# A change to a kernel

A Trainium2 kernel in raw Bass. Each change is traced through the code before it is run; then its result is given, and at the end why.

## The inputs

From the reference program:

~~~python
kernel_name = 'mk_xattn_seq_d1_seqx_r4_9cd3ae'
~~~

The reference program's inputs, by name, type and shape:

~~~text
x: float32 [8, 256, 512]
ctx_2048: float32 [8, 256, 512]
mask_BxS2_bf1: bool [8, 256]
L0_xattn_ln1_w: float32 [512]
L0_xattn_ln1_b: float32 [512]
L0_xattn_q_w: float32 [512, 512]
L0_xattn_q_b: float32 [512]
L0_xattn_k_w: float32 [512, 512]
L0_xattn_k_b: float32 [512]
L0_xattn_v_w: float32 [512, 512]
L0_xattn_v_b: float32 [512]
L0_xattn_cproj_w: float32 [512, 512]
L0_xattn_cproj_b: float32 [512]
L0_xattn_ln2_w: float32 [512]
L0_xattn_ln2_b: float32 [512]
L0_xattn_fc_w: float32 [512, 2048]
L0_xattn_fc_b: float32 [2048]
L0_xattn_proj_w: float32 [2048, 512]
L0_xattn_proj_b: float32 [512]
~~~

## The kernel

This version passes the check below. Parts that the changes do not touch are left out, as marked.

~~~python
import numpy as np
import concourse.bass as bass
from concourse import mybir
from contextlib import ExitStack
fp32 = mybir.dt.float32
fp32r = mybir.dt.float32r
bf16 = mybir.dt.bfloat16
fp16 = mybir.dt.float16
u8 = mybir.dt.uint8
ALU = mybir.AluOpType
ACT = mybir.ActivationFunctionType
AX = mybir.AxisListType
def xattn_kernel(nc, x, ctx_in, mask, ln1_w, ln1_b, q_w, q_b, k_w, k_b, v_w, v_b, c_w, c_b,
                 ln2_w, ln2_b, fc_w, fc_b, proj_w, proj_b, out):
    B, LQ, D = x.shape
# ... lines 16 to 20 left out
    TT = LQ // P
# ... lines 22 to 39 left out
    with ctx:
# ... lines 41 to 79 left out
        att = sb("att", [P, TT, D], fp32, A4)
# ... lines 81 to 135 left out
        psum = ctx.enter_context(nc.psum_tensor("psum", [P, 8, 512], fp32))
        ST, MX, PV, MS = 0, 2, 4, 6
# ... lines 138 to 140 left out
        def product_banks(F):
            return [psum[:, n, 0:HW] for n in (6, 7, 2, 3)]
        def plain_bank(F, i):
            return psum[:, ((2, 3) if F % 2 == 0 else (0, 1) if F == 1 else (6, 7))[i], :]
        def spare_bank(F):
            return psum[:, 7 if F >= PAIRS else 6 if F % 2 else 2, :]
# ... lines 147 to 160 left out
        names = """x_loaded ctx_loaded ln1_loaded qkb_loaded small_loaded mlp_columns_loaded mask_stored out_stored
# ... lines 162 to 169 left out
            s_made fc_mm fc_hi_done fc_lo_done proj_hi_done proj_lo_done y_tr y_affine y_normed t_made y_hi_done y_lo_done
# ... lines 171 to 173 left out
            pb_loaded pb_added out_added y_stats y_mv y_var y_rstd""".split()
        s = {n: ctx.enter_context(nc.semaphore(n)) for n in names}
        wqk_loaded = [[ctx.enter_context(nc.semaphore(f"w{n}_loaded{c}")) for c in range(NG)] for n in "qk"]
        wv_loaded = [ctx.enter_context(nc.semaphore(f"wv_loaded{h}")) for h in range(2)]
        fc_loaded = [ctx.enter_context(nc.semaphore(f"fc_loaded{q}")) for q in range(2)]
        proj_loaded = [ctx.enter_context(nc.semaphore(f"proj_loaded{r}")) for r in range(3)]
        stack_filled = [s["stack_filled0"], s["stack_filled1"]]
        SMALL = 2 * 16
        FILLS = (4 + 1) * 16
        def wait(eng, sem, value):
            if not isinstance(value, int) or value > 0:
                eng.wait_ge(s[sem] if isinstance(sem, str) else sem, value)
        def batch(b):
            return not isinstance(b, int) or 0 <= b < B
        def group(G):
            return not isinstance(G, int) or 0 <= G < GROUPS
        USES = [("qk", 3, 3), ("ctx", 0, 1), ("m", 1, 1), ("ctx", 1, 1), ("c", 1, -2),
                ("qk", 0, 4), ("att", 0, -1), ("m", 2, 2), ("att", 1, -1), ("qk", 1, 5),
                ("v", 0, 1), ("m", 3, 3), ("v", 1, 1), ("qk", 2, 6), ("m", 0, 4),
                ("c", 0, -1), ("x", 0, 2), ("x", 1, 2)]
        BEGIN = [("ctx", 0, 0), ("ctx", 1, 0), ("x", 0, 0), ("x", 1, 0), ("qk", 0, 0),
                ("qk", 1, 1), ("v", 0, 0), ("v", 1, 0), ("qk", 2, 2), ("m", 0, 0),
                ("x", 0, 1), ("x", 1, 1), ("qk", 3, 3), ("ctx", 0, 1), ("ctx", 1, 1),
                ("m", 1, 1), ("qk", 0, 4), ("v", 0, 1), ("m", 2, 2), ("qk", 1, 5),
                ("v", 1, 1), ("m", 3, 3), ("qk", 2, 6), ("m", 0, 4), ("x", 0, 2),
                ("x", 1, 2), ("qk", 3, 7), ("ctx", 0, 2), ("m", 1, 5), ("ctx", 1, 2),
                ("att", 0, 0), ("qk", 0, 8), ("att", 1, 0), ("m", 2, 6), ("qk", 1, 9),
                ("v", 0, 2), ("m", 3, 7), ("v", 1, 2), ("qk", 2, 10), ("m", 0, 8),
                ("c", 0, 0), ("x", 0, 3), ("x", 1, 3)]
        END = [("qk", 3, 27), ("ctx", 0, 7), ("m", 1, 25), ("ctx", 1, 7), ("c", 1, 4),
                ("qk", 0, 28), ("att", 0, 5), ("m", 2, 26), ("att", 1, 5), ("qk", 1, 29),
# ... lines 205 to 211 stand in the diff
        WARM = {("MX", 1, 0): 12, ("MX", 2, 0): 5, ("ST", 30, 0): 20, ("ST", 31, 0): 18, ("V", 31, 0): 20,
                ("attT", 0, 0): 11, ("begin", 0, 0): 36, ("mT", 0, 0): 19}
        def p_slot(g, u):
            return (g % 2) * 2 + u if u < 2 else 2 + u
        def emptied(it, kind, n, off):
            if kind in ("qk", "m"):
                G = it * NG + off
                if not group(G):
                    return None
                return ("qk_lo_done", (G + 1) * 2) if kind == "qk" else ("mrow_ready", G + 1)
            b = it + off
            if kind == "y":
                return ("y_affine", (off + 1) * KT)
            if kind == "sc":
                return ("totals_taken", 1)
            if not batch(b):
                return None
            return {"v": ("v_added", b * 2 + (n + 1)), "att": ("att_lo_done", b * 2 + (n + 1)),
                    "c": ("hidden_added", b * 2 + (n + 1)), "x": (("x_affine_act", "x_affine_dve")[n], b * 2 + 2),
                    "ctx": ("ctx_lo_done", b * 2 + (n + 1))}[kind]
        def parity(kind, n):
            return {"y": n, "sc": 1}[kind] if kind in ("y", "sc") else [u[:2] for u in USES].index((kind, n)) % 2
        def absolute(it, kind, n, off):
            return isinstance(it, int) and (kind, n, it * NG + off if kind in ("qk", "m") else it + off)
        def place(it, kind, n, off):
            return ELSEWHERE.get(absolute(it, kind, n, off), MS + parity(kind, n))
        def in_bank(it, kind, n, off):
            return psum[:, place(it, kind, n, off), :]
        def bank_of(it, kind, n, off):
            key = absolute(it, kind, n, off)
            at = place(it, kind, n, off)
            if key:
                table = BEGIN if key in BEGIN else END
                ahead = [(0, u) for u in table[:table.index(key)]]
                if table is END:
                    ahead = [(B - 3, u) for u in USES] + ahead
            else:
                k = USES.index((kind, n, off))
                ahead = [(it - 1, u) for u in USES] + [(it, u) for u in USES[:k]]
            same = [(i, u) for i, u in ahead if place(i, *u) == at]
            if same:
                wait(nc.tensor, *emptied(same[-1][0], *same[-1][1]))
            return psum[:, at, :]
# ... lines 255 to 276 left out
        def _(sp):
# ... lines 278 to 387 left out
            def load_fc(m):
# ... lines 389 to 392 left out
                wait(sp, "fc_lo_done", m - 1)
# ... lines 394 to 451 left out
        def _(pool):
# ... lines 453 to 498 left out
            def normalise(it, off, t):
                b = it + off
                if batch(b):
                    pool.wait_ge(s["pv_taken"], (b + 1) * 16)
                    a = att[:, t, :].rearrange("p (h d) -> p h d", h=H)
# ... lines 504 to 605 left out
        def _(act):
# ... lines 607 to 623 left out
            def exps(it, off, u):
# ... lines 625 to 636 left out
                act.activation(p32[:, u % 2, :], psum[:, ST + kc, :], ACT.Exp, bias=maskbias[:, kc:kc + 1], scale=SCALE32)
                wait(act, "pv_mm", (G - 1 if u < 2 else G) * 2)
                act.activation(p_hi[:, p_slot(off, u), :], psum[:, ST + kc, :], ACT.Exp, bias=maskbias[:, kc:kc + 1],
# ... lines 640 to 676 left out
            def attention_hi(it, off, j):
                b = it + off
                if batch(b):
                    wait(act, "c_proj", b * 2)
                    act.wait_ge(s["att_tr"], b * 2 + (j + 1))
                    act.activation(att_t[:, 0, 2 * j:2 * j + 2, :], in_bank(it, "att", j, off).rearrange("p (k q) -> p k q", k=2),
# ... lines 683 to 740 left out
                maxima_out(it, 3)
                exps(it, 2, 2)
                second_part(it, q, 1, 0)
                exps(it, 2, 3)
                square_piece(it, 1)
                qk_high(it, 6)
                first_part(it, q, 1, 1)
                exps(it, 3, 0)
                maxima_out(it, 4)
                exps(it, 3, 1)
                affine_x(it, 2)
                exps(it, 3, 2)
                second_part(it, q, 1, 1)
                exps(it, 3, 3)
                mask_columns(it, 1)
            def affine(c, j, t, bank):
                if j == 0:
                    act.wait_ge(s["mlp_columns_loaded"], 3 * 16)
                    act.wait_ge(s["x_lo_done"], B)
                    act.wait_ge(s["qk_stored"], GROUPS * 16)
                act.wait_ge(s["y_tr"], j + 1)
                wait(act, "y_lo_done", y_splits(c))
                for k in range(KT):
                    act.activation(y_t[:, k, t * P:(t + 1) * P], bank[:, k * P:(k + 1) * P], ACT.Identity,
                                   scale=cols[:, LN2W + k:LN2W + k + 1],
                                   bias=cols[:, LN2B + k:LN2B + k + 1]).then_inc(s["y_affine"], 1)
            def square_columns():
                act.wait_ge(s["mlp_columns_loaded"], 3 * 16)
                for n, at in enumerate((LN2W, LN2B)):
                    act.activation(column_squares[:, n * KT:(n + 1) * KT], cols[:, at:at + KT], ACT.Square,
                                   accum_out=column_sums[:, n:n + 1]).then_inc(s["columns_squared"], 1)
                act.activation(proj_sums[:, 0:FT], cols[:, FCB:FCB + FT], ACT.Square,
                               accum_out=fcb_sum).then_inc(s["columns_squared"], 1)
            def fc_high(m):
                p = m % PAIRS
                if m < PAIRS:
                    if p == 3:
                        act.wait_ge(s["p_lo_done"], GROUPS * 4 - 2)
                        act.wait_ge(s["last_lo_done"], 2)
                    if p >= 3:
                        act.wait_ge(s["pv_mm"], GROUPS * 2)
                    if p >= 6:
                        act.wait_ge(s["c_proj"], B * 2)
                        act.wait_ge(s["cb_added"], B * 2)
                        act.wait_ge(s["v_added"], B * 2)
                    act.wait_ge(fc_loaded[m % 2], (m // 2 + 1) * 48)
                    act.activation(w_fc_hi[p][:, A11:A21 + 1, :], fc_raw[m % 2][:, :, :], ACT.Copy,
                                   scale=scales[:, 0:1]).then_inc(s["fc_hi_done"], 1)
                else:
                    act.wait_ge(s["fc_mm"], (p + 1) * 2)
                    act.wait_ge(s["s_made"], (p + 1) * 4)
                    act.activation(w_fc_hi[p][:, S1:S4 + 1, :], fc_s[:, :, :], ACT.Copy,
                                   scale=scales[:, 0:1]).then_inc(s["fc_hi_done"], 1)
            def proj_high(F):
                act.wait_ge(proj_loaded[F % 3], (F // 3 + 1) * 32)
                if F >= PAIRS:
                    act.wait_ge(s["second_made"], 1)
                for i in range(2):
                    tile = ring(F, i)
                    raw = w_proj_raw[tile][:, 1, :]
                    if F < PAIRS:
                        act.activation(w_proj_raw[tile][:, 0, :], raw, ACT.Square,
                                       accum_out=proj_sums[:, F * 2 + i:F * 2 + i + 1]).then_inc(s["proj_squared"], 1)
                        act.wait_ge(s["proj_squared"], F * 2 + i + 1)
                        act.activation(w_proj[tile][:, 0, :], raw, ACT.Copy).then_inc(s["proj_hi_done"], 1)
                    else:
                        act.activation(w_proj16[tile][:, 0, :], raw, ACT.Copy, scale=second_scales[:, 0:1])
                        act.activation(raw, raw, ACT.Copy, scale=second_scales[:, 0:1]).then_inc(s["proj_hi_done"], 1)
            def y0_high(k):
                if k == 0:
                    act.wait_ge(s["y_affine"], CH * KT)
                    act.wait_ge(s["scales_made"], 1)
                    act.wait_ge(s["qk_proj"], GROUPS)
                    act.wait_ge(s["v_proj"], B * 2)
                act.activation(y0_hi[:, k, :], y_t[:, k, :], ACT.Copy, scale=scales[:, 1:2]).then_inc(s["y_hi_done"], 1)
# ... lines 816 to 861 left out
            def begin():
                q_weights_hi(0); k_weights_hi(0); context_hi(0, 0, 0); context_hi(0, 0, 1); affine_x(0, 0); v_weights_hi(0)
                k_weights_hi(1); q_weights_hi(1); x_hi(0, 0); k_weights_hi(2)
                qk_high(0, 0); v_weights_hi(1); q_weights_hi(2)
                qk_high(0, 1); q_weights_hi(3); k_weights_hi(3); first_part(0, 0, 0, 0)
                qk_high(0, 2); c_weights_hi(); maxima_out(0, 0); affine_x(0, 1)
                qk_high(0, 3); context_hi(0, 1, 0); x_hi(0, 1); first_part(0, 0, 0, 1); mask_columns(0, 0); context_hi(0, 1, 1)
                exps(0, 0, 0); exps(0, 0, 1); second_part(0, 0, 0, 0); second_part(0, 0, 0, 1); maxima_out(0, 1); exps(0, 0, 2)
                qk_high(0, 4); exps(0, 0, 3); maxima_out(0, 2); exps(0, 1, 0); first_part(0, 0, 1, 0); exps(0, 1, 1)
                qk_high(0, 5); exps(0, 1, 2); exps(0, 1, 3); exps(0, 2, 0); exps(0, 2, 1); maxima_out(0, 3); exps(0, 2, 2)
                exps(0, 2, 3); first_part(0, 0, 1, 1)
                qk_high(0, 6); maxima_out(0, 4); exps(0, 3, 0); exps(0, 3, 1); affine_x(0, 2); exps(0, 3, 2); exps(0, 3, 3)
                second_part(0, 0, 1, 0); mask_columns(0, 1)
                qk_high(0, 7); exps(0, 4, 0); context_hi(0, 2, 0); x_hi(0, 2); maxima_out(0, 5); exps(0, 4, 1); context_hi(0, 2, 1)
                second_part(0, 0, 1, 1); exps(0, 4, 2); exps(0, 4, 3); attention_hi(0, 0, 0)
                qk_high(0, 8); exps(0, 5, 0); exps(0, 5, 1); maxima_out(0, 6); attention_hi(0, 0, 1); exps(0, 5, 2); exps(0, 5, 3)
                qk_high(0, 9); exps(0, 6, 0); exps(0, 6, 1); exps(0, 6, 2); maxima_out(0, 7); first_part(0, 0, 2, 0)
                first_part(0, 0, 2, 1); exps(0, 6, 3)
                qk_high(0, 10); maxima_out(0, 8); second_part(0, 0, 2, 0); exps(0, 7, 0); exps(0, 7, 1); affine_x(0, 3); exps(0, 7, 2)
                exps(0, 7, 3); second_part(0, 0, 2, 1); mask_columns(0, 2)
            def end():
                qk_high(0, 27); exps(0, 24, 0); context_hi(0, 7, 0); x_hi(0, 7); maxima_out(0, 25); exps(0, 24, 1); context_hi(0, 7, 1)
                exps(0, 24, 2); exps(0, 24, 3)
                qk_high(0, 28); attention_hi(0, 5, 0); exps(0, 25, 0); maxima_out(0, 26); exps(0, 25, 1); attention_hi(0, 5, 1)
                exps(0, 25, 2); square_columns()
                qk_high(0, 29); exps(0, 25, 3); exps(0, 26, 0); exps(0, 26, 1); maxima_out(0, 27); exps(0, 26, 2)
                qk_high(0, 30); exps(0, 26, 3); exps(0, 27, 0); exps(0, 27, 1); maxima_out(0, 28); first_part(0, 0, 7, 0)
                first_part(0, 0, 7, 1); exps(0, 27, 2); exps(0, 27, 3); second_part(0, 0, 7, 0)
                qk_high(0, 31); mask_columns(0, 7); second_part(0, 0, 7, 1); exps(0, 28, 0); exps(0, 28, 1); maxima_out(0, 29)
                exps(0, 28, 2); exps(0, 28, 3); exps(0, 29, 0); attention_hi(0, 6, 0); exps(0, 29, 1); maxima_out(0, 30); exps(0, 29, 2)
# ... lines 892 to 898 stand in the diff
                for p in range(PAIRS):
                    F = c * PAIRS + p
                    n = F + 1
                    if n < CHUNKS * PAIRS:
                        if n >= PAIRS:
                            copy_p1(n)
                        if n != PAIRS:
                            proj_high(n)
                        if n + 2 < PAIRS:
                            fc_high(n + 2)
                        gelus(n)
                        h_high(n)
                        if n == PAIRS:
                            fc_high(n + 2)
                            proj_high(n)
                    if c < CHUNKS - 1 and p in turning(c):
                        t = turning(c).index(p)
                        affine(c + 1, (c + 1) * CH + t, t, spare_bank(F))
                    if PAIRS <= n + 2 < PREPARED and n != PAIRS:
                        fc_high(n + 2)
                    if c < CHUNKS - 1 and p == turning(c)[1] + 1:
                        y_high(c + 1, B11)
                        y_high(c + 1, B21)
                    if c < CHUNKS - 1 and p == turning(c)[3] + 1:
                        y_high(c + 1, B22)
                        y_high(c + 1, T1)
                    if c < CHUNKS - 1 and p == turning(c)[3] + 2:
                        y_high(c + 1, T2)
                        y_high(c + 1, T3)
                        y_high(c + 1, T4)
        @block.vector
        def _(dve):
# ... lines 931 to 950 left out
            def maximum(it, off, h):
# ... lines 952 to 957 left out
                dve.tensor_reduce(out=negm[:, :, h:h + 1], in_=psum[:, MX + h % 2, :].rearrange("p (t k) -> p t k", t=TT),
# ... lines 959 to 987 left out
            def last_low_p(u):
                dve.wait_ge(s["p_hi_done"], (GROUPS - 1) * 4 + u + 1)
                slot = p_slot(GROUPS - 1, u)
                dve.wait_ge(s["pv_mm"], (GROUPS - 2 if u < 2 else GROUPS - 1) * 2)
                dve.tensor_tensor(p_lo[:, slot, :], p32[:, u % 2, :], p_hi[:, slot, :], ALU.subtract).then_inc(s["last_lo_done"], 1)
            def add_hidden(it, off, t):
                b = it + off
                if batch(b):
                    dve.wait_ge(s["c_proj"], b * 2 + (t + 1))
                    dve.wait_ge(s["cb_added"], (b + 1) * 2)
                    h = hidden_tile(b * TT + t)
                    dve.tensor_tensor(h, in_bank(it, "c", t, off), h, ALU.add).then_inc(s["hidden_added"], 1)
# ... lines 1000 to 1070 left out
            def attention_lo(it, off, j):
                b = it + off
                if batch(b):
                    dve.wait_ge(s["att_hi_done"], b * 2 + (j + 1))
                    dve.tensor_tensor(att_t[:, 1, 2 * j:2 * j + 2, :], in_bank(it, "att", j, off).rearrange("p (k q) -> p k q", k=2),
                                      att_t[:, 0, 2 * j:2 * j + 2, :].bitcast(fp32), ALU.subtract).then_inc(s["att_lo_done"], 1)
            def products_out(it, off, t):
                G, g = it * NG + off, off % NG
                if not group(G):
                    return
                if g == 0:
                    wait(dve, "att_tr", (it + off // NG) * 2)
                    dve.wait_ge(s["mask_stored"], 16)
                dve.wait_ge(s["pv_mm"], G * 2 + (t + 1))
                rows = psum[:, PV + t, 0:GH * VW].rearrange("p (h c) -> p h c", c=VW)
                h0 = GH * g
                dve.tensor_reduce(out=att[:, t, h0 * HD:(h0 + GH) * HD].rearrange("p (h d) -> p h d", h=GH),
                                  in_=rows[:, :, 1:VW].rearrange("p h (s d) -> p h d s", s=3),
                                  axis=AX.X, op=ALU.add).then_inc(s["pv_taken"], 1)
                dve.reciprocal(rl[:, t, h0:h0 + GH], rows[:, :, 0]).then_inc(s["pv_taken"], 1)
            def step(it, q):
                low_parts(it, 3)
                context_lo(it, 1, 0)
                products_out(it, -1, 0)
                products_out(it, -1, 1)
# ... lines 1096 to 1102 left out
                add_hidden(it, -2, 1)
# ... lines 1104 to 1108 left out
                products_out(it, 0, 0)
                maximum(it, 3, 2)
                attention_lo(it, -1, 1)
                products_out(it, 0, 1)
# ... lines 1113 to 1117 left out
                products_out(it, 1, 0)
                rest_of_v(it, q, 1, 0)
                products_out(it, 1, 1)
# ... lines 1121 to 1128 left out
                products_out(it, 2, 0)
                products_out(it, 2, 1)
# ... lines 1131 to 1133 left out
                add_hidden(it, -1, 0)
# ... lines 1135 to 1149 left out
            def take_totals():
                dve.wait_ge(s["totals_mm"], 1)
                dve.tensor_scalar(totals[:, :], psum[:, place(0, "sc", 0, 0), 0:2], 2.0 ** -28, 1e-30, ALU.mult,
# ... lines 1153 to 1161 left out
            def first_high(m):
                dve.wait_ge(fc_loaded[m], 48)
                dve.tensor_scalar(w_fc_hi[m][:, A11:A21 + 1, :], fc_raw[m][:, :, :], scales[:, 0:1], None,
                                  ALU.mult).then_inc(s["fc_hi_done"], 1)
            def block_sums(m):
# ... lines 1167 to 1169 left out
                dve.wait_ge(s["fc_lo_done"], m)
# ... lines 1171 to 1176 left out
            def fc_low(m):
                p = m % PAIRS
                blocks = slice(A11, A21 + 1) if m < PAIRS else slice(S1, S4 + 1)
                dve.wait_ge(s["fc_hi_done"], m + 1)
                dve.scalar_tensor_tensor(out=w_fc_lo[p][:, blocks, :], in0=(fc_raw[m % 2] if m < PAIRS else fc_s)[:, :, :],
                                         scalar=scales[:, 0:1], in1=w_fc_hi[p][:, blocks, :], op0=ALU.mult,
                                         op1=ALU.subtract).then_inc(s["fc_lo_done"], 1)
# ... lines 1184 to 1193 left out
            def y0_low(k):
                dve.wait_ge(s["y_hi_done"], k + 1)
                dve.scalar_tensor_tensor(out=y0_lo[:, k, :], in0=y_t[:, k, :], scalar=scales[:, 1:2], in1=y0_hi[:, k, :],
                                         op0=ALU.mult, op1=ALU.subtract).then_inc(s["y_lo_done"], 1)
# ... lines 1198 to 1243 left out
            def second_take():
                dve.wait_ge(s["second_mm"], 1)
                dve.tensor_scalar(second_totals[:, :], psum[:, 3, 0:2], 2.0 ** -28, 1e-30, ALU.mult,
# ... lines 1247 to 1259 left out
            def ln2_stats(j):
                if isinstance(j, int) and j == 0:
                    dve.wait_ge(s["hidden_added"], CH)
                    dve.wait_ge(s["ln_rstd"], B)
                    dve.wait_ge(s["x_normed"], B * 2)
                if isinstance(j, int) and j == CH:
                    dve.wait_ge(s["hidden_added"], B * 2)
                wait(dve, "y_rstd", j)
                wait(dve, "y_normed", j)
                statistics(j, [j], "y_stats", "y_mv", "y_var")
            def ln2_norm(j, t):
                dve.wait_ge(s["y_rstd"], j + 1)
                wait(dve, "y_tr", j - 1)
                if isinstance(j, int) and j == 0:
                    dve.wait_ge(s["ctx_tr"], B * 2)
                dve.tensor_scalar(yn[:, t % 2, :], hidden_tile(j), mv[:, 0, 0:1], rstd[:, 0:1],
                                  ALU.subtract, ALU.mult).then_inc(s["y_normed"], 1)
            def begin():
# ... lines 1278 to 1284 left out
                low_parts(0, 3); context_lo(0, 1, 0); maximum(0, 1, 3); x_lo(0, 1); split_maxima(0, 1); context_lo(0, 1, 1)
                maximum(0, 2, 0); maximum(0, 2, 1); rest_of_v(0, 0, 0, 1); third_part(0, 0, 0, 0); third_part(0, 0, 0, 1)
                maximum(0, 2, 2); maximum(0, 2, 3)
                low_parts(0, 4); split_maxima(0, 2); x_statistics(0, 2); add_values(0, 1, 0); maximum(0, 3, 0); maximum(0, 3, 1)
                products_out(0, 0, 0); maximum(0, 3, 2); maximum(0, 3, 3)
                low_parts(0, 5); split_maxima(0, 3); products_out(0, 0, 1); maximum(0, 4, 0); maximum(0, 4, 1); products_out(0, 1, 0)
                add_values(0, 1, 1); maximum(0, 4, 2); maximum(0, 4, 3); products_out(0, 1, 1); split_maxima(0, 4); normed_x(0, 2)
                low_parts(0, 6); rest_of_v(0, 0, 1, 0); maximum(0, 5, 0); maximum(0, 5, 1); affine_x(0, 2); products_out(0, 2, 0)
                products_out(0, 2, 1); rest_of_v(0, 0, 1, 1); maximum(0, 5, 2); maximum(0, 5, 3)
                low_parts(0, 7); split_maxima(0, 5); products_out(0, 3, 0); products_out(0, 3, 1); context_lo(0, 2, 0); maximum(0, 6, 0)
                third_part(0, 0, 1, 0); x_lo(0, 2); context_lo(0, 2, 1); maximum(0, 6, 1); maximum(0, 6, 2); third_part(0, 0, 1, 1)
                attention_lo(0, 0, 0); maximum(0, 6, 3)
                low_parts(0, 8); split_maxima(0, 6); attention_lo(0, 0, 1); maximum(0, 7, 0); maximum(0, 7, 1); maximum(0, 7, 2)
                low_parts(0, 9); maximum(0, 7, 3); products_out(0, 4, 0); products_out(0, 4, 1); split_maxima(0, 7); add_values(0, 2, 0)
                maximum(0, 8, 0); maximum(0, 8, 1); maximum(0, 8, 2); x_statistics(0, 3); rest_of_v(0, 0, 2, 0); add_values(0, 2, 1)
                products_out(0, 5, 0); maximum(0, 8, 3); split_maxima(0, 8); products_out(0, 5, 1); maximum(0, 9, 0)
                low_parts(0, 10); maximum(0, 9, 1); normed_x(0, 3); products_out(0, 6, 0); add_hidden(0, 0, 0); rest_of_v(0, 0, 2, 1)
                maximum(0, 9, 2); affine_x(0, 3); maximum(0, 9, 3); third_part(0, 0, 2, 0); products_out(0, 6, 1); split_maxima(0, 9)
            def end():
                third_part(0, 0, 6, 1); maximum(0, 26, 0)
                low_parts(0, 27); products_out(0, 23, 0); context_lo(0, 7, 0); maximum(0, 26, 1); x_lo(0, 7); context_lo(0, 7, 1)
                products_out(0, 23, 1); add_hidden(0, 4, 1); maximum(0, 26, 2); ln2_stats(0); maximum(0, 26, 3)
                low_parts(0, 28); split_maxima(0, 26); attention_lo(0, 5, 0); maximum(0, 27, 0); maximum(0, 27, 1)
                products_out(0, 24, 0); products_out(0, 24, 1); ln2_norm(0, 0); attention_lo(0, 5, 1); maximum(0, 27, 2)
                maximum(0, 27, 3); split_maxima(0, 27)
                low_parts(0, 29); add_values(0, 7, 0); products_out(0, 25, 0); maximum(0, 28, 0); maximum(0, 28, 1); maximum(0, 28, 2)
                total_sums(); ln2_stats(1); maximum(0, 28, 3)
                low_parts(0, 30); split_maxima(0, 28); add_values(0, 7, 1); maximum(0, 29, 0); products_out(0, 25, 1); maximum(0, 29, 1)
                maximum(0, 29, 2); maximum(0, 29, 3); take_totals(); rest_of_v(0, 0, 7, 0); products_out(0, 26, 0); products_out(0, 26, 1)
                rest_of_v(0, 0, 7, 1); third_part(0, 0, 7, 0); split_maxima(0, 29); third_part(0, 0, 7, 1)
                low_parts(0, 31); make_scales(); products_out(0, 27, 0); add_hidden(0, 5, 0); products_out(0, 27, 1); maximum(0, 30, 0)
# ... lines 1316 to 1323 stand in the diff
            def add_out(c, t):
                dve.wait_ge(s["acc_ready"], c * CH + t + 1)
                dve.wait_ge(s["pb_added"], c * CH + (t + 1))
                h = hidden_tile(c * CH + t)
                if c == 0:
                    dve.tensor_tensor(h, psum[:, ACC[t], :], h, ALU.add).then_inc(s["out_added"], 1)
                else:
                    if c == 1 and t == 0:
                        dve.wait_ge(s["second_made"], 3)
                    dve.scalar_tensor_tensor(out=h, in0=psum[:, ACC[t], :], scalar=second_gain, in1=h, op0=ALU.mult,
                                             op1=ALU.add).then_inc(s["out_added"], 1)
            for c in range(CHUNKS):
                for p in range(PAIRS):
                    n = c * PAIRS + p + 1
                    if c > 0 and p == 0:
                        for t in range(CH):
                            add_out(c - 1, t)
                    if n == PAIRS - 1:
                        second_sum()
                    if n == PAIRS:
                        second_take()
                    if PAIRS <= n < CHUNKS * PAIRS:
                        post_products(n)
                    if n == PAIRS:
                        second_make()
                    if has_next(c) and p == turning(c)[1] + 2:
                        y_low(c + 1, B11)
                        y_low(c + 1, B21)
                    if PAIRS <= n + 2 < PREPARED:
                        block_sums(n + 2)
                    if has_next(c) and p + 1 in turning(c):
                        ln2_stats((c + 1) * CH + turning(c).index(p + 1))
                    if n < CHUNKS * PAIRS:
                        h_low(n)
                    if has_next(c) and p + 1 in turning(c):
                        ln2_norm((c + 1) * CH + turning(c).index(p + 1), turning(c).index(p + 1))
                    if n + 2 < PREPARED:
                        fc_low(n + 2)
# ... lines 1362 to 1373 left out
        def _(pe):
# ... lines 1375 to 1386 left out
            keep_warm(psum[:, ST, :], "begin", 0, 0)
            pe.wait_ge(s["ident_ready"], 1)
            def transposed_scores(it, off, u):
# ... lines 1390 to 1396 left out
                keep_warm(psum[:, ST + kc, :], "ST", G, u)
                if u == 0:
                    pe.wait_ge(s["m_stored"], (G + 1) * 16)
                for hh in range(2):
                    h = GH * (off % NG) + 2 * (u // 2) + hh
                    ins = nc.tensor.matmul(psum[:, ST + kc, hh * LQ:(hh + 1) * LQ],
# ... lines 1403 to 1405 left out
            def scores(it, off, hh):
# ... lines 1407 to 1411 left out
                keep_warm(psum[:, MX + hh % 2, :], "MX", G, hh)
# ... lines 1413 to 1415 left out
                for t in range(TT):
                    ins = nc.tensor.matmul(psum[:, MX + hh % 2, t * LK:(t + 1) * LK],
# ... lines 1418 to 1425 left out
            def project_k():
                bank = bank_of(0, "qk", 0, 0)
# ... lines 1428 to 1431 left out
            def project_qk(it, off):
# ... lines 1433 to 1437 left out
                bank = in_bank(it, "qk", 0, off) if ahead else bank_of(it, "qk", off % NG, off)
                keep_warm(psum[:, ST, :] if ahead else bank, "qk", G, 0)
# ... lines 1440 to 1448 left out
            def project_v(it, off, t):
                if not batch(it + off):
                    return
                bank = bank_of(it, "v", t, off)
# ... lines 1453 to 1456 left out
            def project_c(it, off, t):
                b = it + off
                if not batch(b):
                    return
                bank = bank_of(it, "c", t, off)
                keep_warm(bank, "c", b, t)
                pe.wait_ge(s["att_lo_done"], (b + 1) * 2)
                wait(pe, "w_lo_pool", KT)
                three_passes(bank, [(att_t[:, 0, k, t * P:(t + 1) * P], att_t[:, 1, k, t * P:(t + 1) * P],
                                     w_att[:, 3, 0, k, :], w_att[:, 3, 1, k, :]) for k in range(KT)]).then_inc(s["c_proj"], 1)
# ... lines 1467 to 1471 left out
            def transpose_ctx(it, off, j):
                b = it + off
                if batch(b):
                    bank = bank_of(it, "ctx", j, off)
# ... lines 1476 to 1478 left out
            def transpose_x(it, off, j):
                b = it + off
                if batch(b):
                    bank = bank_of(it, "x", j, off)
# ... lines 1483 to 1485 left out
            def transpose_att(it, off, j):
                b = it + off
                if batch(b):
                    bank = bank_of(it, "att", j, off)
                    keep_warm(bank, "attT", b, j)
                    pe.wait_ge(s["att_normed"], (b + 1) * 2)
                    turn(bank, lambda i, t: att[:, t, (2 * j + i) * P:(2 * j + i + 1) * P], "att_tr")
            def values(it, q, off, t):
                G, g = it * NG + off, off % NG
                if not group(G):
                    return
                b = it + off // NG
                v = vparts[(q + off // NG) % 2]
                wait(pe, "pv_taken", (G - 1) * 4 + (2 * t + 2))
                if isinstance(G, int) and G == 0:
                    wait(pe, *emptied(0, *last_in(PV + t)))
                keep_warm(psum[:, PV + t, :], "V", G, t)
                if isinstance(G, int) and G == GROUPS - 1:
                    pe.wait_ge(s["p_lo_done"], G * 4 + 2)
                    pe.wait_ge(s["last_lo_done"], 2)
                else:
                    pe.wait_ge(s["p_lo_done"], (G + 1) * 4)
                pe.wait_ge(s["v_split"], (b + 1) * 2)
                for hh in range(GH):
                    o = psum[:, PV + t, hh * VW:(hh + 1) * VW]
                    for kc in range(KC):
                        slot = p_slot(g, (hh // 2) * 2 + kc)
                        cut = slice((hh % 2) * LQ + t * P, (hh % 2) * LQ + (t + 1) * P)
                        nc.tensor.matmul(o, p_hi[:, slot, cut], v[kc][:, GH * g + hh, :],
                                         start=(kc == 0), stop=False)
                        ins = nc.tensor.matmul(o[:, 0:VW_LO], p_lo[:, slot, cut], v[kc][:, GH * g + hh, 0:VW_LO],
                                               start=False, stop=(kc == KC - 1))
                ins.then_inc(s["pv_mm"], 1)
            def transpose_max(it, off):
# ... lines 1520 to 1522 left out
                bank = bank_of(it, "m", off % NG, off)
# ... lines 1524 to 1528 left out
            def step(it, q):
# ... lines 1530 to 1533 left out
                values(it, q, -1, 0)
                values(it, q, -1, 1)
# ... lines 1536 to 1540 left out
                project_c(it, -2, 1)
# ... lines 1542 to 1547 left out
                values(it, q, 0, 0)
                values(it, q, 0, 1)
# ... lines 1550 to 1562 left out
                values(it, q, 1, 0)
                transposed_scores(it, 2, 2)
                transpose_max(it, 3)
                values(it, q, 1, 1)
# ... lines 1567 to 1574 left out
                values(it, q, 2, 0)
                values(it, q, 2, 1)
# ... lines 1577 to 1580 left out
                project_c(it, -1, 0)
# ... lines 1582 to 1587 left out
            def plain_products(F):
                if F == 0:
                    pe.wait_ge(s["max_taken"], GROUPS * 4)
                if F == 1:
                    pe.wait_ge(s["p_hi_done"], GROUPS * 4)
                if F == 3:
                    pe.wait_ge(s["hidden_added"], B * 2)
                pe.wait_ge(s["fc_lo_done"], F + 1)
                if F - 2 in turning(0):
                    pe.wait_ge(s["y_affine"], (CH + turning(0).index(F - 2) + 1) * KT)
                for i in range(2):
                    wait(pe, "h_done", (F - 2) * 2 + i + 1)
                    for k in range(KT):
                        at, half = ((A21, A22), (A11, A12))[i][k // 2], slice(k % 2 * P, (k % 2 + 1) * P)
                        w_hi, w_lo = w_fc_hi[F][:, at, half], w_fc_lo[F][:, at, half]
                        pe.wait_ge(s["y_lo_done"], k + 1)
                        nc.tensor.matmul(plain_bank(F, i), w_hi, y0_hi[:, k, :], start=(k == 0), stop=False)
                        nc.tensor.matmul(plain_bank(F, i), w_hi, y0_lo[:, k, :], start=False, stop=False)
                        ins = nc.tensor.matmul(plain_bank(F, i), w_lo, y0_hi[:, k, :], start=False, stop=(k == KT - 1))
                    ins.then_inc(s["fc_mm"], 1)
            def product(F, bank, a, b, done):
                c, p = F // PAIRS, F % PAIRS
                if c == 1:
                    pe.wait_ge(s["fc_lo_done"], PAIRS + p + 1)
# ... lines 1612 to 1644 left out
            def proj(F, i, t):
# ... lines 1646 to 1648 left out
                acc = psum[:, ACC[t], :]
# ... lines 1650 to 1670 left out
            def sum_totals():
                bank = bank_of(0, "sc", 0, 0)
                pe.wait_ge(s["totals_summed"], 4)
                nc.tensor.matmul(bank[:, 0:2], spark[:, :], totals_bf[:, 0:2], start=True, stop=True).then_inc(s["totals_mm"], 1)
            def transpose_y(j, t, bank):
                pe.wait_ge(s["y_normed"], j + 1)
                wait(pe, "y_affine", (j - 1) * KT)
                for k in range(KT):
                    ins = nc.tensor.transpose(bank[:, k * P:(k + 1) * P], yn[:, t % 2, k * P:(k + 1) * P], ident[:, :])
                ins.then_inc(s["y_tr"], 1)
            def begin():
# ... lines 1682 to 1690 left out
                transposed_scores(0, 1, 0); transpose_max(0, 2); scores(0, 3, 1); transposed_scores(0, 1, 1); values(0, 0, 0, 0)
                project_qk(0, 5); scores(0, 3, 2); transposed_scores(0, 1, 2); scores(0, 3, 3); values(0, 0, 0, 1)
                transposed_scores(0, 1, 3); project_v(0, 1, 1); transposed_scores(0, 2, 0); scores(0, 4, 0); transpose_max(0, 3)
                scores(0, 4, 1); transposed_scores(0, 2, 1); values(0, 0, 1, 0); values(0, 0, 1, 1); transposed_scores(0, 2, 2)
                scores(0, 4, 2); scores(0, 4, 3); transposed_scores(0, 2, 3)
                project_qk(0, 6); transpose_max(0, 4); transposed_scores(0, 3, 0); values(0, 0, 2, 0); scores(0, 5, 0)
                transposed_scores(0, 3, 1); values(0, 0, 2, 1); transpose_x(0, 2, 0); scores(0, 5, 1); transposed_scores(0, 3, 2)
                transpose_x(0, 2, 1); transposed_scores(0, 3, 3); scores(0, 5, 2)
                project_qk(0, 7); transposed_scores(0, 4, 0); scores(0, 5, 3); transpose_ctx(0, 2, 0); values(0, 0, 3, 0)
                values(0, 0, 3, 1); transposed_scores(0, 4, 1); transposed_scores(0, 4, 2); transpose_max(0, 5); scores(0, 6, 0)
                transpose_ctx(0, 2, 1); scores(0, 6, 1); transposed_scores(0, 4, 3); scores(0, 6, 2); transpose_att(0, 0, 0)
                project_qk(0, 8); scores(0, 6, 3); transposed_scores(0, 5, 0); transposed_scores(0, 5, 1); scores(0, 7, 0)
                values(0, 0, 4, 0); values(0, 0, 4, 1); transpose_att(0, 0, 1); transpose_max(0, 6); transposed_scores(0, 5, 2)
                scores(0, 7, 1); transposed_scores(0, 5, 3)
                project_qk(0, 9); scores(0, 7, 2); transposed_scores(0, 6, 0); scores(0, 7, 3); project_v(0, 2, 0); values(0, 0, 5, 0)
                transposed_scores(0, 6, 1); scores(0, 8, 0); scores(0, 8, 1); transposed_scores(0, 6, 2); values(0, 0, 5, 1)
                transpose_max(0, 7); scores(0, 8, 2); project_v(0, 2, 1); transposed_scores(0, 6, 3); scores(0, 8, 3)
                project_qk(0, 10); transposed_scores(0, 7, 0); scores(0, 9, 0); transpose_max(0, 8); scores(0, 9, 1); values(0, 0, 6, 0)
                values(0, 0, 6, 1); transposed_scores(0, 7, 1); project_c(0, 0, 0); transpose_x(0, 3, 0); transposed_scores(0, 7, 2)
                scores(0, 9, 2); transposed_scores(0, 7, 3); scores(0, 9, 3); transpose_x(0, 3, 1)
            def end():
                project_qk(0, 27); transposed_scores(0, 24, 0); scores(0, 26, 0); transpose_ctx(0, 7, 0); values(0, 0, 23, 0)
                scores(0, 26, 1); transposed_scores(0, 24, 1); scores(0, 26, 2); transposed_scores(0, 24, 2); transpose_max(0, 25)
                values(0, 0, 23, 1); transpose_ctx(0, 7, 1); project_c(0, 4, 1); transposed_scores(0, 24, 3)
                project_qk(0, 28); scores(0, 26, 3); transpose_att(0, 5, 0); scores(0, 27, 0); transposed_scores(0, 25, 0)
                transposed_scores(0, 25, 1); values(0, 0, 24, 0); values(0, 0, 24, 1); scores(0, 27, 1); transpose_max(0, 26)
                transpose_att(0, 5, 1); transposed_scores(0, 25, 2); scores(0, 27, 2)
                project_qk(0, 29); scores(0, 27, 3); transposed_scores(0, 25, 3); transposed_scores(0, 26, 0); project_v(0, 7, 0)
                transposed_scores(0, 26, 1); values(0, 0, 25, 0); scores(0, 28, 0); transpose_max(0, 27); scores(0, 28, 1)
                values(0, 0, 25, 1); transposed_scores(0, 26, 2); transposed_scores(0, 26, 3); scores(0, 28, 2)
                project_qk(0, 30); scores(0, 28, 3); project_v(0, 7, 1); transposed_scores(0, 27, 0); scores(0, 29, 0)
                transposed_scores(0, 27, 1); sum_totals(); values(0, 0, 26, 0); scores(0, 29, 1); transpose_max(0, 28); scores(0, 29, 2)
                transposed_scores(0, 27, 2); values(0, 0, 26, 1); scores(0, 29, 3); transposed_scores(0, 27, 3)
                project_qk(0, 31); transposed_scores(0, 28, 0); project_c(0, 5, 0); transposed_scores(0, 28, 1); values(0, 0, 27, 0)
                transposed_scores(0, 28, 2); transpose_max(0, 29); values(0, 0, 27, 1); scores(0, 30, 0); project_c(0, 5, 1)
                transposed_scores(0, 28, 3); scores(0, 30, 1); transposed_scores(0, 29, 0); scores(0, 30, 2); transpose_att(0, 6, 0)
                scores(0, 30, 3); transposed_scores(0, 29, 1); transposed_scores(0, 29, 2); values(0, 0, 28, 0); transpose_max(0, 30)
                values(0, 0, 28, 1); scores(0, 31, 0); transpose_att(0, 6, 1); transposed_scores(0, 29, 3); transposed_scores(0, 30, 0)
                scores(0, 31, 1); transposed_scores(0, 30, 1); transpose_y(0, 0, bank_of(0, "y", 0, 0)); scores(0, 31, 2); scores(0, 31, 3)
# ... lines 1730 to 1736 stand in the diff
            for c in range(CHUNKS):
                for p in range(PAIRS):
                    F = c * PAIRS + p
                    n = F + 1
                    if F == 0:
                        continue
                    if n < PAIRS:
                        plain_products(n)
                    elif n < CHUNKS * PAIRS:
                        seven_products(n)
                    if c < CHUNKS - 1 and p in turning(c):
                        t = turning(c).index(p)
                        if c == 0:
                            pe.wait_ge(s["hidden_added"], B * 2)
                            pe.wait_ge(s["h_done"], F * 2 + 1)
                        else:
                            pe.wait_ge(s["u2_done"], n - PAIRS + 1)
                        transpose_y((c + 1) * CH + t, t, spare_bank(F))
                    if p == PAIRS - 1:
                        last_proj(F)
                    else:
                        proj_tile(F, 0)
                        proj_tile(F, 1)
_INS = ["x", "ctx_2048", "mask_BxS2_bf1"] + ["L0_xattn_" + n for n in (
    "ln1_w", "ln1_b", "q_w", "q_b", "k_w", "k_b", "v_w", "v_b", "cproj_w", "cproj_b",
    "ln2_w", "ln2_b", "fc_w", "fc_b", "proj_w", "proj_b")]
_OUTS = [((8, 256, 512), "float32")]
def kernel(**inputs):
    import numpy as _np
    import concourse.bacc as _bacc
    from concourse import mybir as _mybir
# ... lines 1768 to 1783 left out
~~~

## The check

Each version is built for the chip and then run in the instruction-level simulator with its race detector on. The run must end, and the outputs must be finite and agree with the reference within bounds. A version can fail by a data race, a semaphore race, a deadlock, NaN or inf, wrong values, a read of memory that it has not written, or a refusal by the build. The simulator fills memory that was never written with NaN and refuses most reads of bytes that still belong to an earlier tile.

## Change 1, to the kernel above

~~~diff
--- before.py
+++ after.py
@@ -205,7 +205,7 @@
                 ("v", 0, 7), ("m", 3, 27), ("qk", 2, 30), ("v", 1, 7), ("sc", 0, 0), ("m", 0, 28),
                 ("qk", 3, 31), ("c", 0, 5), ("m", 1, 29), ("c", 1, 5), ("att", 0, 6),
                 ("m", 2, 30), ("att", 1, 6), ("y", 0, 0), ("m", 3, 31), ("y", 1, 1),
-                ("y", 0, 2), ("c", 0, 6), ("y", 1, 3), ("c", 1, 6), ("att", 0, 7),
+                ("y", 0, 2), ("c", 0, 6), ("y", 0, 3), ("c", 1, 6), ("att", 0, 7),
                 ("att", 1, 7), ("c", 0, 7), ("c", 1, 7)]
         ELSEWHERE = {("ctx", 0, 0): PV, ("ctx", 1, 0): PV + 1, ("qk", 1, 1): PV, ("qk", 2, 2): PV + 1, ("v", 0, 0): ST, ("v", 1, 0): ST + 1,
                      ("att", 1, 7): MS + 1}
@@ -892,7 +892,7 @@
                 attention_hi(0, 6, 1); exps(0, 29, 3); exps(0, 30, 0); affine(0, 0, 0, psum[:, MS, :]); exps(0, 30, 1); exps(0, 30, 2)
                 maxima_out(0, 31); exps(0, 30, 3); affine(0, 1, 1, psum[:, MS + 1, :]); exps(0, 31, 0); exps(0, 31, 1)
                 affine(0, 2, 2, psum[:, MS, :]); exps(0, 31, 2); exps(0, 31, 3)
-                affine(0, 3, 3, psum[:, MS + 1, :]); y0_high(0); y0_high(1); y0_high(2); y0_high(3)
+                affine(0, 3, 3, psum[:, MS, :]); y0_high(0); y0_high(1); y0_high(2); y0_high(3)
                 gelu_table(); fc_high(2); proj_high(0); gelus(0); attention_hi(0, 7, 0); attention_hi(0, 7, 1); h_high(0)
             iterations(act, begin, step, end)
             for c in range(CHUNKS):
@@ -1316,8 +1316,8 @@
                 add_hidden(0, 5, 1); maximum(0, 30, 1); maximum(0, 30, 2); maximum(0, 30, 3); split_maxima(0, 30); attention_lo(0, 6, 0)
                 ln2_norm(1, 1); ln2_stats(2); maximum(0, 31, 0); attention_lo(0, 6, 1); products_out(0, 28, 0); products_out(0, 28, 1)
                 maximum(0, 31, 1); maximum(0, 31, 2); maximum(0, 31, 3); products_out(0, 29, 0); split_maxima(0, 31); ln2_norm(2, 2)
-                ln2_stats(3); products_out(0, 29, 1); first_high(0); fc_low(0); products_out(0, 30, 0); first_high(1); fc_low(1)
-                ln2_norm(3, 3); last_low_p(1); add_hidden(0, 6, 0); products_out(0, 30, 1); last_low_p(3); y0_low(0); y0_low(1); y0_low(2); y0_low(3)
+                ln2_stats(3); products_out(0, 29, 1); first_high(0); fc_low(0); products_out(0, 30, 0); ln2_norm(3, 3); last_low_p(1); first_high(1)
+                products_out(0, 30, 1); add_hidden(0, 6, 0); last_low_p(3); fc_low(1); y0_low(0); y0_low(1); y0_low(2); y0_low(3)
                 products_out(0, 31, 0); add_hidden(0, 6, 1); products_out(0, 31, 1); fc_low(2); attention_lo(0, 7, 0)
                 attention_lo(0, 7, 1); h_low(0); add_hidden(0, 7, 0); add_hidden(0, 7, 1)
             iterations(dve, begin, step, end)
@@ -1730,7 +1730,7 @@
                 values(0, 0, 29, 0); values(0, 0, 29, 1); transposed_scores(0, 30, 2); transposed_scores(0, 30, 3); transpose_max(0, 31)
                 transpose_y(1, 1, bank_of(0, "y", 1, 1)); transpose_y(2, 2, bank_of(0, "y", 0, 2)); transposed_scores(0, 31, 0); transposed_scores(0, 31, 1)
                 values(0, 0, 30, 0); values(0, 0, 30, 1); transposed_scores(0, 31, 2); project_c(0, 6, 0); transposed_scores(0, 31, 3)
-                transpose_y(3, 3, bank_of(0, "y", 1, 3)); values(0, 0, 31, 0); project_c(0, 6, 1); values(0, 0, 31, 1); plain_products(0)
+                transpose_y(3, 3, bank_of(0, "y", 0, 3)); values(0, 0, 31, 0); project_c(0, 6, 1); values(0, 0, 31, 1); plain_products(0)
                 transpose_att(0, 7, 0); transpose_att(0, 7, 1); plain_products(1); project_c(0, 7, 0); project_c(0, 7, 1)
                 proj_tile(0, 0); proj_tile(0, 1)
             iterations(pe, begin, step, end)
~~~

### Trace

1. The hunks, in order.
- The END table: `("y", 1, 3)` becomes `("y", 0, 3)`. This alters the bank and the emptying waits of the MS pair, PSUM banks 6 and 7.
- ACT: `affine(3, ...)` reads `psum[:, MS, :]`, bank 6 instead of 7.
- DVE: `ln2_norm(3, 3)` and `last_low_p(1)` move ahead of `first_high(1)`. `products_out(0, 30, 1)`, `add_hidden(0, 6, 0)` and `last_low_p(3)` move ahead of `fc_low(1)`. Semaphores: y_normed, last_lo_done, fc_hi_done, pv_taken, hidden_added, fc_lo_done.
- PE: `transpose_y(3, 3, bank_of(0, "y", 0, 3))`.

2. Do writer and reader of y3 agree on the bank? `parity` gives n = 0 for y, so `place` is 6, and ACT reads MS = 6. By USES index, c0 is 15 (bank 7) and c1 is 4 (bank 6). They agree.

3. Are the MS reuses still guarded? With KT = 4:
- y3 follows y2 in bank 6 and waits y_affine 12.
- c(1,6) follows y3 and waits y_affine 16.
- att(0,7) follows c(1,6) and waits hidden_added 14.
- att(1,7), placed in bank 7, now follows c(0,6) and waits hidden_added 13; `add_hidden(0, 6, 0)` supplies it.
- c(0,7) and c(1,7) follow att(1,7) and att(0,7).
Each wait names the last reader of its bank, so no bank is overwritten early.

4. Does the new DVE order close a cycle? `ln2_norm(3, 3)` waits `y_tr` 2, met by `transpose_y(1, ...)`; the producer of y_rstd is in left-out lines. `last_low_p(1)` waits p_hi_done 126, from exps(31,1), which precedes affine(2) on ACT. On PE, values(30,1) needs pv_taken 120 from products_out(29,1), earlier on DVE. project_c(6,0) needs y_affine 8 and att_lo_done 14, both earlier. exps(31,3) gives p_hi_done 128 for `last_low_p(3)`; it needs scores that PE issues before y3. values(31,0) needs pv_taken 122 and last_lo_done 2, both supplied without it. No cycle appears.

5. yn slot: `yn[:, t % 2, :]` with t = 3 is slot 1, last read by transpose_y(1), and `y_tr` >= 2 covers that. Nothing is overwritten early.

6. Now the semaphore with increments from two engines. `first_high(0)` and `first_high(1)` on DVE each do `.then_inc(s["fc_hi_done"], 1)`, and so does ACT's `fc_high(2)`. `fc_low(1)` does `dve.wait_ge(s["fc_hi_done"], m + 1)`, value 2. Can fc_high(2) supply the second count before first_high(1) has completed?

7. In the old order, `fc_low(1)` stood ahead of `ln2_norm(3, 3)`. transpose_y(3) waits `y_normed` 4, affine(3) waits `y_tr` 4, and `y0_high(0)` waits `y_affine` CH * KT = 16, all ahead of `fc_high(2)` on ACT. So ACT's increment came after the passing of fc_low(1)'s wait.

8. In the new order, y_normed 4 is given before `first_high(1)` is issued. The waits of ACT up to fc_high(2) that are printed are:
- affine(3): y_tr 4. PE reaches it through ts(31,3) and y_affine 12, neither needing first_high(1).
- y0_high: y_affine 16, scales_made, qk_proj, v_proj. All are earlier work.
- fc_high(2): `fc_loaded[0]` at (2 // 2 + 1) * 48 = 96. The load's printed wait is `fc_lo_done` m - 1 = 1, which `fc_low(0)` gives, ahead of first_high(1).
exps(31,3) can at most need last_low_p(1), also ahead of it. gelu_table and the rest of SP are left out.

9. Does DVE's own order close it? Between first_high(1) and fc_low(1) stand products_out(30,1), add_hidden(6,0) and last_low_p(3), waiting on pv_mm, c_proj, hidden work and p_hi_done. None waits on first_high(1)'s completion. The Trainium skill's VectorE page says that its pipeline drain does not make a same-engine read after write safe without a semaphore, so issue order is no substitute. The value 2 can therefore be met as first_high(0) + first_high(1) or as first_high(0) + fc_high(2).

10. Weighing: the bank move is consistent and no deadlock was found. What remains is the fc_hi_done count: two unordered increments, from DVE and ACT, can meet the wait of `fc_low(1)`. That ambiguity holds whatever the actual timing. A stale read of `w_fc_hi[1]` would only follow from it. The forecast is a report of a semaphore race on fc_hi_done, subject to an ordering hidden in the left-out lines.

Verdict before the run: it fails with a semaphore race (chance of passing: 14 in 100).

### Result

The version failed with a semaphore race.

~~~text
SemaphoreRace: Activation (I-2902) increments semaphore 179:fc_hi_done from 2 to 3 and is not ordered after DVE (I-4967)'s wait for it >= 2, which can be met by DVE (I-4956) (incremented it to 2) and also by this update: on hardware the wait may pass after either.
~~~

## Trying a fix

Step 10, resting on steps 8 and 9, found this: Activation I-2902 is `fc_high(2)` incrementing fc_hi_done from 2 to 3, DVE I-4956 is `first_high(1)`, and I-4967 is `fc_low(1)` waiting for 2. ACT's increment must follow that wait.

~~~diff
--- before.py
+++ after.py
@@ -775,4 +775,6 @@
                 p = m % PAIRS
                 if m < PAIRS:
+                    if p == 2:
+                        act.wait_ge(s["fc_lo_done"], 2)
                     if p == 3:
                         act.wait_ge(s["p_lo_done"], GROUPS * 4 - 2)
~~~

`fc_lo_done` reaches 2 only through `fc_low(0)` and `fc_low(1)`; `fc_low(2)` itself needs `fc_high(2)`. ACT's increment therefore follows the disputed wait, and the new DVE order stays. The added risk is a cycle: `fc_low(1)` sits behind `products_out(30, 1)`, `add_hidden(0, 6, 0)` and `last_low_p(3)`, whose printed producers precede `fc_high(2)`. Left-out Pool work or a second race could still fail it, but neither looks likely. Chance of passing: 87 in 100.

The patched version passed the check.

The run confirms that the new wait orders the two engines and that no deadlock or second fault follows in the simulator; the patched version was not run on a chip. "ACT's increment must follow that wait" is too strong: ordering it after `first_high(1)`'s increment would also do. The patch cures the fault, keeps the bank move and the DVE order, and gives up the overlap of `fc_high(2)` with `fc_low(1)`.

## Why change 1 failed

With every increment adding 1, as here, a wait for at least a count is safe from an increment that it did not count only where that increment is ordered after the wait, or after the increments that it counted. Before the change the chain through `y_normed` 4, `y_tr` 4 and `y_affine` 16 gave the first of these; once `ln2_norm(3, 3)` moved ahead of `first_high(1)`, it gave neither.

On a chip the count can be met by `first_high(0)` plus `fc_high(2)`. `fc_low(1)`'s wait then does not show that `first_high(1)` has landed; the Trainium skill's VectorE page says the drain does not make a same-engine read after write safe. Three DVE calls stand between the two, and the same page says that one intervening DVE op removes the stale read, so a stale read is not shown (not run).

The trace in hindsight. The forecast was right, and by the cause that the run reported. Steps 6 to 9 decided it, and they hold: two incrementing engines, the old order, and its loss. The result settles the doubt left in step 8: nothing in the left-out lines ordered ACT's increment after the wait or after the increments that it counted. Step 4's producer of y_rstd also rested on left-out lines. The pass of the patched version supports steps 2 to 5, since the bank move and the DVE order stand there unchanged.

To carry over. When a wait for at least a count, or an increment that it counts, moves against other work, and another engine also increments the semaphore, check that each increment that the wait does not count is still ordered after the wait or after the increments that it counts.
